# A change to a kernel

A Trainium2 kernel in Tile for eight cores. Each change is traced through the code before it is run; then its result is given, and at the end why.

## The inputs

From the reference program:

~~~python
kernel_name = 'mk_seq_postln_d1_jaxref_r4_94e149'
~~~

The reference program's inputs, by name, type and shape, before any split over the cores:

~~~text
L0_attn_x: bfloat16 [16, 1024, 256]
L0_attn_qW: bfloat16 [4, 64, 64]
L0_attn_qb: bfloat16 [4, 64]
L0_attn_kW: bfloat16 [4, 64, 64]
L0_attn_kb: bfloat16 [4, 64]
L0_attn_vW: bfloat16 [4, 64, 64]
L0_attn_vb: bfloat16 [4, 64]
L0_attn_oW: bfloat16 [4, 64, 64]
L0_attn_ob: bfloat16 [4, 64]
L0_attn_J: bfloat16 [256]
L0_ffn_router_w: bfloat16 [16, 256]
L0_ffn_correction_bias: bfloat16 [16]
L0_ffn_gate_w: bfloat16 [16, 256, 64]
L0_ffn_up_w: bfloat16 [16, 256, 64]
L0_ffn_down_w: bfloat16 [16, 64, 256]
L0_ffn_shared_gate_w: bfloat16 [512, 256]
L0_ffn_shared_up_w: bfloat16 [512, 256]
L0_ffn_shared_down_w: bfloat16 [256, 512]
~~~

## The kernel

This version passes the check below.

~~~python
import math
import numpy as np
import ml_dtypes
import concourse.bass as bass
import concourse.tile as tile
from concourse import mybir
BF = mybir.dt.bfloat16
F32 = mybir.dt.float32
I32 = mybir.dt.int32
AF = mybir.ActivationFunctionType
OP = mybir.AluOpType
AX = mybir.AxisListType
T = 1024
NB = 2
D = 256
def input_shard_spec():
    return {"L0_attn_x": (("core_a", "core_b", "hbm"), None, None)}
def _constants():
    f = np.zeros((128, 128 * (1 + 8 + 8 + 16) + 128), np.float32)
    ident = np.eye(128, dtype=np.float32)
    ns = np.zeros((128, 8, 128), np.float32)
    rb = np.zeros((128, 8, 128), np.float32)
    for i in range(8):
        for c in range(4):
            for d in range(16):
                ns[32 * c + d, i, 16 * i + d] = 1
                rb[16 * i + d, i, 32 * c + d] = 1
    ss = np.zeros((128, 4, 32), np.float32)
    sb = np.zeros((128, 4, 4, 128), np.float32)
    for g in range(4):
        for j in range(4):
            ss[32 * j + 16, g, 4 * g + j] = 1
            ss[32 * j + 16, g, 16 + 4 * g + j] = 1
            for q in range(4):
                sb[32 * q + 4 * g + j, q, g, 32 * j : 32 * j + 32] = 1
    return (
        np.concatenate(
            [ident, ns.reshape(128, -1), rb.reshape(128, -1), ss.reshape(128, -1), sb.reshape(128, -1)],
            axis=1,
        ).astype(ml_dtypes.bfloat16),
        ident,
    )
MIX = [[0, 1, 2, 3], [5, 0, 3, 6], [6, 7, 0, 1], [7, 2, 5, 0]]
BSIGN = np.array([[1, 1, 1, 1], [-1, 1, -1, 1], [-1, 1, 1, -1], [-1, -1, 1, 1]], np.float32)
def kernel(tc: tile.TileContext, ins: dict, outs: list) -> None:
    nc = tc.nc
    I = {k.replace("L0_", ""): v for k, v in ins.items()}
    x_in = I["attn_x"]
    out = outs[0]
    cb_np, id_np = _constants()
    cb_dram = nc.inline_tensor(cb_np, name="const_bf")
    id_dram = nc.inline_tensor(id_np, name="const_id")
    sg_dram = nc.inline_tensor(BSIGN, name="const_sign")
    from contextlib import ExitStack
    with ExitStack() as es:
        P1 = es.enter_context(tc.sbuf_pool(name="p1", bufs=1))
        P2 = es.enter_context(tc.sbuf_pool(name="p2", bufs=2))
        PP = es.enter_context(tc.sbuf_pool(name="pp", bufs=18))
        PB = es.enter_context(tc.tile_pool(name="big", bufs=3, space=bass.MemoryType.PSUM))
        PM = es.enter_context(tc.tile_pool(name="misc", bufs=2, space=bass.MemoryType.PSUM))
        DR = es.enter_context(tc.tile_pool(name="dram", bufs=2, space=bass.MemoryType.DRAM))
        def big():
            return PB.tile([128, 2, 512], F32, name="big")
        def misc():
            return PM.tile([128, 512], F32, name="misc")
        xtok = P1.tile([128, NB, 8, D], BF, name="xtok")
        for b in range(NB):
            for hf in range(2):
                (nc.sync if hf == 0 else nc.scalar).dma_start(
                    out=xtok[:, b, 4 * hf : 4 * hf + 4, :],
                    in_=x_in[b, 512 * hf : 512 * hf + 512, :].rearrange("(n p) c -> p n c", p=128),
                )
            if b == 0:
                const = P1.tile([128, cb_np.shape[1]], BF, name="const")
                nc.sync.dma_start(out=const[:], in_=cb_dram[:, :])
                wst = {}
                for m in ("k", "q", "v"):
                    wst[m] = P1.tile([128, 8, 64], BF, name="wst_" + m)
                    for hf in range(2):
                        (nc.scalar if hf == 0 else nc.gpsimd).dma_start(
                            out=wst[m][64 * hf : 64 * hf + 64, 0:4, :],
                            in_=I["attn_%sW" % m][:, :, :].rearrange("w d o -> d w o"),
                        )
                bst = P1.tile([4, 4, 64], BF, name="bst")
                for n, m in enumerate("qkvo"):
                    nc.gpsimd.dma_start(out=bst[:, n, :], in_=I["attn_%sb" % m][:, :])
                sgn = P1.tile([4, 4], F32, name="sgn")
                nc.gpsimd.dma_start(out=sgn[:], in_=sg_dram[:, :])
        ident = const[:, 0:128]
        o_ = 128
        NSEL = const[:, o_ : o_ + 1024].rearrange("p (i m) -> p i m", i=8)
        o_ += 1024
        RBC = const[:, o_ : o_ + 1024].rearrange("p (i m) -> p i m", i=8)
        o_ += 1024
        SSEL = const[:, o_ : o_ + 128].rearrange("p (g m) -> p g m", g=4)
        o_ += 128
        SBC = const[:, o_ : o_ + 2048].rearrange("p (q g m) -> p q g m", q=4, g=4)
        identf = P1.tile([128, 128], F32, name="identf")
        nc.sync.dma_start(out=identf[:], in_=id_dram[:, :])
        wq = P1.tile([128, 2, 4, 4, 32], BF, name="wq")
        wk = P1.tile([128, 2, 4, 4, 32], BF, name="wk")
        wv = P1.tile([128, 2, 4, 64], BF, name="wv")
        nc.gpsimd.memset(wk[:], 0.0)
        nc.gpsimd.memset(wq[:], 0.0)
        bl = P1.tile([4, 2, 4, 4, 32], BF, name="bl")
        nc.vector.memset(bl[:], 0.0)
        ones4 = P1.tile([4, 128], BF, name="ones4")
        nc.vector.memset(ones4[:], 1.0)
        V = [P1.tile([128, 8, 288], BF, name="V%d" % b) for b in range(NB)]
        for b in range(NB):
            nc.gpsimd.memset(V[b][:], 1.0)
        def build(m, dst, engs):
            nc.vector.tensor_scalar_mul(wst[m][:, 4:8, :], wst[m][:, 0:4, :], -1.0)
            n = 0
            for ci in range(4):
                h0 = 64 * (ci % 2)
                kc = ci // 2
                for co in range(4):
                    src = wst[m][h0 : h0 + 64, MIX[ci][co], :]
                    if m != "v":
                        s = src.rearrange("p (g d) -> p g d", g=4)
                        d = dst[h0 : h0 + 64, kc, :, co, 0:16]
                    else:
                        s = src
                        d = dst[h0 : h0 + 64, kc, co, :]
                    e = engs[n % len(engs)]
                    n += 1
                    if e is nc.scalar:
                        e.copy(d, s)
                    else:
                        e.tensor_copy(d, s)
        build("k", wk, [nc.vector, nc.scalar, nc.gpsimd])
        build("q", wq, [nc.vector, nc.scalar, nc.gpsimd])
        for co in range(4):
            nc.vector.tensor_scalar_mul(
                bl[:, :, :, co, 0:16],
                bst[:, 0:2, :].rearrange("p m (g d) -> p m g d", g=4),
                sgn[:, co : co + 1],
            )
        pb_ = misc()
        for m in range(2):
            for g in range(4):
                nc.tensor.matmul(
                    pb_[:, 4 * m + g : 4 * m + g + 1],
                    lhsT=bl[:, m, g, :, :].rearrange("p c d -> p (c d)"),
                    rhs=ones4[:, 0:1],
                    start=True,
                    stop=True,
                )
        bcol = P1.tile([128, 8], F32, name="bcol")
        nc.vector.tensor_copy(bcol[:], pb_[:, 0:8])
        blr = P1.tile([4, 2, 4, 64], BF, name="blr")
        for co in range(4):
            nc.vector.tensor_scalar_mul(blr[:, :, co, :], bst[:, 2:4, :], sgn[:, co : co + 1])
        pr_ = misc()
        nc.tensor.matmul(
            pr_[:], lhsT=ones4[:], rhs=blr[:].rearrange("p m c o -> p (m c o)"), start=True, stop=True
        )
        brow = P1.tile([128, 2, 256], F32, name="brow")
        nc.vector.tensor_copy(brow[:], pr_[:].rearrange("p (m o) -> p m o", m=2))
        xT = [P1.tile([128, 2, T], BF, name="xT%d" % b) for b in range(NB)]
        KT = [P1.tile([128, 4, T], BF, name="KT%d" % b) for b in range(NB)]
        QT = [P1.tile([128, 4, T], BF, name="QT%d" % b) for b in range(NB)]
        def xpose(b, hf, head):
            t = misc()
            tb = t[:].bitcast(BF).rearrange("p (k n) -> p k n", k=2)
            for i in range(4):
                for kc in range(2):
                    nc.tensor.transpose(
                        tb[:, kc, 128 * i : 128 * i + 128],
                        xtok[:, b, 4 * hf + i, 128 * kc : 128 * kc + 128],
                        ident,
                    )
            nc.vector.tensor_copy(xT[b][:, :, 512 * hf : 512 * hf + 512], tb)
        class Norm:
            pass
        def norm_begin(b, m, head):
            st = Norm()
            st.b, st.m, st.head = b, m, head
            st.qb = P1.tile([128, 8, 512], BF, name="qb")
            st.sq = P1.tile([128, 8, 512], BF, name="sq")
            st.w = wq if m == "q" else wk
            st.mi = 0 if m == "q" else 1
            return st
        def norm_proj(st, pair):
            t = big()
            for h in range(2):
                i = 2 * pair + h
                blk, g = i // 4, i % 4
                for kc in range(2):
                    nc.tensor.matmul(
                        t[:, h, :],
                        lhsT=st.w[:, kc, g, :, :].rearrange("p c d -> p (c d)"),
                        rhs=xT[st.b][:, kc, 512 * blk : 512 * blk + 512],
                        start=(kc == 0),
                        stop=(kc == 1),
                    )
            for h in range(2):
                i = 2 * pair + h
                g = i % 4
                col = bcol[:, 4 * st.mi + g : 4 * st.mi + g + 1]
                nc.vector.tensor_scalar_add(st.qb[:, i, :], t[:, h, :], col)
                if st.head:
                    nc.scalar.activation(st.sq[:, i, :], t[:, h, :], AF.Square, bias=col)
                else:
                    nc.gpsimd.tensor_tensor(st.sq[:, i, :], st.qb[:, i, :], st.qb[:, i, :], op=OP.mult)
        def newton(y, v, iters, pool, tag, last=None):
            sh = list(v.shape)
            vh = pool.tile(sh, F32, name=tag + "_vh")
            t = pool.tile(sh, F32, name=tag + "_t")
            nc.vector.tensor_scalar(
                y.bitcast(I32), v.bitcast(I32), -0.5, 1597463007.0, op0=OP.mult, op1=OP.add
            )
            nc.vector.tensor_scalar_mul(vh[:], v, -0.5)
            for k in range(iters):
                nc.vector.tensor_tensor(t[:], y, y, op=OP.mult)
                nc.vector.tensor_tensor(t[:], t[:], vh[:], op=OP.mult)
                dst = last if (last is not None and k == iters - 1) else y
                nc.vector.scalar_tensor_tensor(dst, t[:], 1.5, y, op0=OP.add, op1=OP.mult)
        def norm_sum(st):
            n2 = misc()
            for i in range(8):
                nc.tensor.matmul(n2[:], lhsT=NSEL[:, i, :], rhs=st.sq[:, i, :], start=(i == 0), stop=(i == 7))
            v = P1.tile([128, 512], F32, name="nv")
            y = P1.tile([128, 512], F32, name="ny")
            st.r = P1.tile([128, 512], BF, name="nr")
            nc.vector.tensor_scalar_add(v[:], n2[:], 1e-6)
            newton(y[:], v[:], 2, P1, "nn", last=st.r[:])
        def norm_mul(st, pair):
            t = big()
            dst = QT[st.b] if st.m == "q" else KT[st.b]
            for h in range(2):
                i = 2 * pair + h
                nc.tensor.matmul(t[:, h, :], lhsT=RBC[:, i, :], rhs=st.r[:], start=True, stop=True)
            for h in range(2):
                i = 2 * pair + h
                blk, g = i // 4, i % 4
                nc.vector.tensor_tensor(
                    dst[:, g, 512 * blk : 512 * blk + 512], st.qb[:, i, :], t[:, h, :], op=OP.mult
                )
        def vproj(b, pr):
            t = misc()
            for h in range(2):
                st = 2 * pr + h
                for kc in range(2):
                    nc.tensor.matmul(
                        t[:, 256 * h : 256 * h + 256],
                        lhsT=xT[b][:, kc, 128 * st : 128 * st + 128],
                        rhs=wv[:, kc, :, :].rearrange("p c o -> p (c o)"),
                        start=(kc == 0),
                        stop=(kc == 1),
                    )
            for h in range(2):
                st = 2 * pr + h
                nc.vector.tensor_tensor(
                    V[b][:, st, 0:272].rearrange("p (h d) -> p h d", d=17)[:, :, 0:16],
                    t[:, 256 * h : 256 * h + 256].rearrange("p (h d) -> p h d", d=16),
                    brow[:, 0, :].rearrange("p (h d) -> p h d", d=16),
                    op=OP.add,
                )
        def proj_pieces(b, head):
            ps = []
            ps.append(lambda: xpose(b, 0, head))
            ps.append(lambda: xpose(b, 1, head))
            for m in ("k", "q"):
                box = {}
                def beg(m=m, box=box):
                    box["s"] = norm_begin(b, m, head)
                    norm_proj(box["s"], 0)
                ps.append(beg)
                for pr in range(1, 4):
                    ps.append(lambda pr=pr, box=box: norm_proj(box["s"], pr))
                ps.append(lambda box=box: norm_sum(box["s"]))
                for pr in range(4):
                    ps.append(lambda pr=pr, box=box: norm_mul(box["s"], pr))
            for pr in range(4):
                ps.append(lambda pr=pr: vproj(b, pr))
            return ps
        pro = proj_pieces(0, True)
        for p in pro[:-4]:
            p()
        build("v", wv, [nc.gpsimd, nc.vector])
        for p in pro[-4:]:
            p()
        wo = P1.tile([128, 4, 256], BF, name="wo")
        wg = P1.tile([128, 2, 1536], BF, name="wg")
        wu = P1.tile([128, 2, 1536], BF, name="wu")
        wd = P1.tile([128, 12, 256], BF, name="wd")
        rw = P1.tile([128, 2, 16], F32, name="rw")
        cbias = P1.tile([128, 16], F32, name="cbias")
        def late_weights():
            ps = []
            def loads():
                nc.gpsimd.memset(wo[:], 0.0)
                ost = P1.tile([16, 4, 8, 64], BF, name="ost", tag="qb")
                for g in range(4):
                    nc.sync.dma_start(
                        out=ost[:, g, 0:4, :],
                        in_=I["attn_oW"][:, 16 * g : 16 * g + 16, :].rearrange("w d o -> d w o"),
                    )
                for kc in range(2):
                    for w, nm in ((wg, "gate"), (wu, "up")):
                        nc.sync.dma_start(
                            out=w[:, kc, 0:1024].rearrange("p (e h) -> p e h", e=16),
                            in_=I["ffn_%s_w" % nm][:, 128 * kc : 128 * kc + 128, :].rearrange("e p h -> p e h"),
                        )
                nc.sync.dma_start(
                    out=wd[:, 0:8, :],
                    in_=I["ffn_down_w"][:, :, :].rearrange("(k e) h c -> (e h) k c", e=2),
                )
                return ost
            box = {}
            def p0():
                box["ost"] = loads()
                sst = P1.tile([128, 3, 4, 256], BF, name="sst", tag="sq")
                nc.sync.dma_start(
                    out=sst[:, 0], in_=I["ffn_shared_gate_w"][:, :].rearrange("(n p) c -> p n c", p=128)
                )
                nc.sync.dma_start(
                    out=sst[:, 1], in_=I["ffn_shared_up_w"][:, :].rearrange("(n p) c -> p n c", p=128)
                )
                nc.sync.dma_start(
                    out=sst[:, 2].rearrange("p a c -> p (a c)").rearrange("p (n s) -> p n s", n=2),
                    in_=I["ffn_shared_down_w"][:, :].rearrange("(n p) s -> p n s", p=128),
                )
                rst = P1.tile([16, 256], BF, name="rst")
                nc.sync.dma_start(out=rst[:], in_=I["ffn_router_w"][:, :])
                cst = P1.tile([128, 16], BF, name="cst")
                nc.sync.dma_start(
                    out=cst[:], in_=I["ffn_correction_bias"][:].unsqueeze(0).partition_broadcast(128)
                    if False
                    else bass_bcast(I["ffn_correction_bias"], 128, 16)
                )
                box.update(sst=sst, rst=rst, cst=cst)
            ps.append(p0)
            def p1():
                ost = box["ost"]
                nc.gpsimd.tensor_scalar(ost[:, :, 4:8, :], ost[:, :, 0:4, :], -1.0, 0.0, op0=OP.mult, op1=OP.add)
                for ci in range(4):
                    for co in range(4):
                        nc.gpsimd.tensor_copy(
                            wo[32 * ci : 32 * ci + 16, :, 64 * co : 64 * co + 64], ost[:, :, MIX[ci][co], :]
                        )
                nc.gpsimd.tensor_copy(cbias[:], box["cst"][:])
            ps.append(p1)
            def tr(which, half):
                sst = box["sst"]
                t = misc()
                tb = t[:].bitcast(BF)
                if which < 2:
                    dst = (wg, wu)[which]
                    for kc in range(2):
                        for i in range(2):
                            n = 2 * half + i
                            nc.tensor.transpose(
                                tb[:, 256 * kc + 128 * i : 256 * kc + 128 * i + 128],
                                sst[:, which, n, 128 * kc : 128 * kc + 128],
                                ident,
                            )
                    nc.vector.tensor_copy(
                        dst[:, :, 1024 + 256 * half : 1024 + 256 * half + 256],
                        tb[:, 0:512].rearrange("p (k n) -> p k n", k=2),
                    )
                else:
                    src = sst[:, 2].rearrange("p a c -> p (a c)").rearrange("p (n s) -> p n s", n=2)
                    for i in range(2):
                        ch = 2 * half + i
                        for n in range(2):
                            nc.tensor.transpose(
                                tb[:, 256 * i + 128 * n : 256 * i + 128 * n + 128],
                                src[:, n, 128 * ch : 128 * ch + 128],
                                ident,
                            )
                    nc.vector.tensor_scalar_mul(
                        wd[:, 8 + 2 * half : 10 + 2 * half, :],
                        tb[:, 0:512].rearrange("p (k n) -> p k n", k=2),
                        0.5,
                    )
            for which in range(3):
                for half in range(2):
                    ps.append(lambda which=which, half=half: tr(which, half))
            def rt():
                t = misc()
                tb = t[:].bitcast(BF)
                for kc in range(2):
                    nc.tensor.transpose(
                        tb[:, 16 * kc : 16 * kc + 16], box["rst"][:, 128 * kc : 128 * kc + 128], ident[0:16, 0:16]
                    )
                nc.vector.tensor_copy(rw[:], tb[:, 0:32].rearrange("p (k e) -> p k e", k=2))
            ps.append(rt)
            return ps
        def bass_bcast(h, p, n):
            a = h[:]
            return bass.AP(tensor=a.tensor, offset=a.offset, ap=[[0, p], [1, n]])
        class Blk:
            pass
        def attn_units(b, t0, TB):
            nsc = 512 // TB
            U = 8 // nsc
            B = Blk()
            B.b, B.t0, B.TB = b, t0, TB
            B.P = {}
            B.O = P2.tile([128, 4, TB], BF, name="O")
            def unit(g, u):
                tl = [big(), big()]
                for s in range(nsc):
                    sc = nsc * u + s
                    for j in range(4):
                        nc.tensor.matmul(
                            tl[j // 2][:, j % 2, s * TB : (s + 1) * TB],
                            lhsT=KT[b][32 * j : 32 * j + 32, g, 128 * sc : 128 * sc + 128],
                            rhs=QT[b][32 * j : 32 * j + 32, g, t0 : t0 + TB],
                            start=True,
                            stop=True,
                        )
                for k in range(2):
                    p = PP.tile([128, 2, 512], BF, name="P")
                    nc.scalar.activation(p[:], tl[k][:], AF.Exp, scale=0.25)
                    B.P[(g, u, k)] = p
            def burst(g):
                av = misc()
                for sc in range(8):
                    u, s = sc // nsc, sc % nsc
                    for j in range(4):
                        h = 4 * j + g
                        nc.tensor.matmul(
                            av[32 * j : 32 * j + 32, 0:TB],
                            lhsT=V[b][:, sc, 17 * h : 17 * h + 32],
                            rhs=B.P[(g, u, j // 2)][:, j % 2, s * TB : (s + 1) * TB],
                            start=(sc == 0),
                            stop=(sc == 7),
                        )
                nc.vector.tensor_copy(B.O[:, g, :], av[:, 0:TB])
            B.units = [(g, u) for g in range(4) for u in range(U)]
            B.U = U
            B.unit, B.burst = unit, burst
            return B
        def post_pieces(B):
            b, t0, TB = B.b, B.t0, B.TB
            nq = TB // 128
            ps = []
            S = Blk()
            def sums():
                cs = misc()
                for q in range(nq):
                    for g in range(4):
                        nc.tensor.matmul(
                            cs[32 * q : 32 * q + 32, 0:128],
                            lhsT=SSEL[:, g, :],
                            rhs=B.O[:, g, 128 * q : 128 * q + 128],
                            start=(g == 0),
                            stop=(g == 3),
                        )
                S.rc = P2.tile([128, 128], BF, name="rc")
                with nc.allow_low_precision(reason="softmax denominators, used in bf16"):
                    nc.vector.reciprocal(S.rc[0 : 32 * nq, :], cs[0 : 32 * nq, 0:128])
                S.On = P1.tile([128, 4, TB], BF, name="On")
            ps.append(sums)
            def bc(g):
                t = misc()
                for q in range(nq):
                    nc.tensor.matmul(
                        t[:, 128 * q : 128 * q + 128],
                        lhsT=SBC[0 : 32 * nq, q, g, :],
                        rhs=S.rc[0 : 32 * nq, :],
                        start=True,
                        stop=True,
                    )
                nc.vector.tensor_tensor(S.On[:, g, :], B.O[:, g, :], t[:, 0:TB], op=OP.mult)
            for g in range(4):
                ps.append(lambda g=g: bc(g))
            def ln_stats(y, mv, i):
                st = P2.tile([128, 6], F32, name="bst6")
                nc.vector.bn_stats(st[:], y)
                nc.vector.bn_aggr(mv[:, i, :], st[:])
            def ln_rstd(mv, n, tag):
                v = P2.tile([128, n], F32, name=tag + "v")
                y = P2.tile([128, n], F32, name=tag + "y")
                nc.vector.tensor_scalar_add(v[:], mv[:, 0:n, 1], 1e-5)
                newton(y[:], v[:], 3, P2, tag)
                return y
            def oproj(pr):
                if pr == 0:
                    S.y = P1.tile([128, 4, 256], F32, name="y1", tag="qb")
                    S.mv = P2.tile([128, 4, 2], F32, name="mv1")
                n = min(2, nq)
                t = misc()
                for i in range(n):
                    tt = 2 * pr + i
                    xt = (t0 // 128) + tt
                    xb = P2.tile([128, 256], F32, name="xb")
                    nc.gpsimd.tensor_tensor(xb[:], xtok[:, b, xt, :], brow[:, 1, :], op=OP.add)
                    for g in range(4):
                        nc.tensor.matmul(
                            t[:, 256 * i : 256 * i + 256],
                            lhsT=S.On[:, g, 128 * tt : 128 * tt + 128],
                            rhs=wo[:, g, :],
                            start=(g == 0),
                            stop=(g == 3),
                        )
                    nc.vector.tensor_tensor(S.y[:, tt, :], t[:, 256 * i : 256 * i + 256], xb[:], op=OP.add)
                    ln_stats(S.y[:, tt, :], S.mv, tt)
            for pr in range(max(1, nq // 2)):
                ps.append(lambda pr=pr: oproj(pr))
            def ln1():
                S.x1 = P1.tile([128, 4, 256], F32, name="x1")
                r = ln_rstd(S.mv, nq, "l1")
                for tt in range(nq):
                    nc.vector.tensor_scalar(
                        S.x1[:, tt, :], S.y[:, tt, :], S.mv[:, tt, 0:1], r[:, tt : tt + 1],
                        op0=OP.subtract, op1=OP.mult,
                    )
            ps.append(ln1)
            FB = min(256, TB)
            for f in range(TB // FB):
                ps += ffn_pieces(S, b, t0 + f * FB, f * FB // 128, FB, ln_stats, ln_rstd)
            return ps
        blk_no = [0]
        def ffn_pieces(S, b, t0, tt0, FB, ln_stats, ln_rstd):
            nt = FB // 128
            nch = 512 // FB
            F = Blk()
            ps = []
            def xt():
                t = misc()
                for kc in range(2):
                    for i in range(nt):
                        nc.tensor.transpose(
                            t[:, FB * kc + 128 * i : FB * kc + 128 * i + 128],
                            S.x1[:, tt0 + i, 128 * kc : 128 * kc + 128],
                            identf[:],
                        )
                F.xb = P2.tile([128, 2, FB], BF, name="x1Tb")
                F.xf = P1.tile([128, 2, FB], F32, name="x1Tf", tag="ny")
                tv = t[:, 0 : 2 * FB].rearrange("p (k n) -> p k n", k=2)
                nc.vector.tensor_copy(F.xb[:], tv)
                nc.vector.tensor_copy(F.xf[:], tv)
                F.h = P2.tile([128, 12, FB], BF, name="h")
            ps.append(xt)
            def router():
                n = nt
                t = misc()
                for i in range(n):
                    for kc in range(2):
                        nc.tensor.matmul(
                            t[:, 16 * i : 16 * i + 16],
                            lhsT=F.xf[:, kc, 128 * i : 128 * i + 128],
                            rhs=rw[:, kc, :],
                            start=(kc == 0),
                            stop=(kc == 1),
                        )
                R = lambda nm, sh: P1.tile([128] + sh, F32, name="r_" + nm)
                G = nc.vector
                s = R("s", [n, 16])
                sb = R("sb", [n, 16])
                nc.scalar.activation(s[:].rearrange("p n e -> p (n e)"), t[:, 0 : 16 * n], AF.Exp, scale=-1.0)
                G.tensor_scalar_add(s[:], s[:], 1.0)
                G.reciprocal(s[:], s[:])
                G.tensor_tensor(sb[:], s[:], cbias[:].unsqueeze(1).to_broadcast([128, n, 16]), op=OP.add)
                q = sb[:].rearrange("p n (g e) -> p (n g) e", g=4)
                mx = R("mx", [4 * n, 2])
                sm = R("sm", [4 * n, 2])
                gs = R("gs", [4 * n])
                g2 = R("g2", [4 * n])
                G.tensor_tensor(mx[:], q[:, :, 0:2], q[:, :, 2:4], op=OP.max)
                G.tensor_tensor(sm[:], q[:, :, 0:2], q[:, :, 2:4], op=OP.add)
                G.tensor_tensor(gs[:], mx[:, :, 0], mx[:, :, 1], op=OP.add)
                G.tensor_tensor(g2[:], sm[:, :, 0], sm[:, :, 1], op=OP.max)
                G.tensor_tensor(gs[:], gs[:], g2[:], op=OP.max)
                gt = R("gt", [n, 4, 4])
                eq = R("eq", [n, 4, 4])
                gv = gs[:].rearrange("p (n g) -> p n g", g=4)
                other = gv.unsqueeze(2).to_broadcast([128, n, 4, 4])
                mine = gv.unsqueeze(3).to_broadcast([128, n, 4, 4])
                G.tensor_tensor(gt[:], other, mine, op=OP.is_gt)
                G.tensor_tensor(eq[:], other, mine, op=OP.is_equal)
                G.tensor_tensor(eq[:], eq[:], tri[:].unsqueeze(1).to_broadcast([128, n, 4, 4]), op=OP.mult)
                G.tensor_tensor(gt[:], gt[:], eq[:], op=OP.add)
                rk = R("rk", [n, 4])
                G.reduce_sum(rk[:], gt[:], axis=AX.X)
                G.tensor_scalar(rk[:], rk[:], 1.5, -1e30, op0=OP.is_gt, op1=OP.mult)
                mk = R("mk", [n, 16])
                G.tensor_tensor(
                    mk[:].rearrange("p n (g e) -> p n g e", g=4),
                    sb[:].rearrange("p n (g e) -> p n g e", g=4),
                    rk[:].unsqueeze(3).to_broadcast([128, n, 4, 4]),
                    op=OP.add,
                )
                t8 = R("t8", [n, 8])
                rep = R("rep", [n, 16])
                for i in range(n):
                    G.max(t8[:, i, :], mk[:, i, :])
                G.tensor_copy(t8[:, :, 4:8], t8[:, :, 0:4])
                for i in range(n):
                    G.match_replace(rep[:, i, :], t8[:, i, :], mk[:, i, :], 1e30)
                G.tensor_tensor(rep[:], rep[:], mk[:], op=OP.not_equal)
                G.tensor_tensor(s[:], s[:], rep[:], op=OP.mult)
                ws = R("ws", [n])
                G.reduce_sum(ws[:], s[:], axis=AX.X)
                G.tensor_scalar_add(ws[:], ws[:], 1e-20)
                G.reciprocal(ws[:], ws[:])
                G.tensor_scalar_mul(ws[:], ws[:], 0.5)
                G.tensor_tensor(s[:], s[:], ws[:].unsqueeze(2).to_broadcast([128, n, 16]), op=OP.mult)
                t2 = misc()
                for i in range(n):
                    nc.tensor.transpose(t2[0:16, 128 * i : 128 * i + 128], s[:, i, :], identf[:])
                ct = P2.tile([16, FB], BF, name="ct")
                G.tensor_copy(ct[:], t2[0:16, 0:FB])
                cd = DR.tile([16, 256], BF, name="cd")
                nc.sync.dma_start(out=cd[:, 0:FB], in_=ct[:])
                F.cb = P1.tile([128, 8, FB], BF, name="cb", tag="sq")
                a = cd[:, 0:FB]
                for e1 in range(2):
                    nc.sync.dma_start(
                        out=F.cb[64 * e1 : 64 * e1 + 64, :, :],
                        in_=bass.AP(
                            tensor=a.tensor, offset=a.offset + 256 * e1, ap=[[0, 64], [512, 8], [1, FB]]
                        ),
                    )
            ps.append(router)
            def chunk(c0):
                t = big()
                for half, w in ((0, wg), (1, wu)):
                    for i in range(nch):
                        c = c0 + i
                        for kc in range(2):
                            nc.tensor.matmul(
                                t[:, half, FB * i : FB * i + FB],
                                lhsT=w[:, kc, 128 * c : 128 * c + 128],
                                rhs=F.xb[:, kc, :],
                                start=(kc == 0),
                                stop=(kc == 1),
                            )
                th = P2.tile([128, 512], F32, name="th")
                a = P2.tile([128, 512], F32, name="a")
                nc.scalar.activation(th[:], t[:, 0, :], AF.Tanh, scale=0.5)
                nc.vector.scalar_tensor_tensor(a[:], th[:], 1.0, t[:, 0, :], op0=OP.add, op1=OP.mult)
                hv = F.h[:, c0 : c0 + nch, :].rearrange("p c n -> p (c n)")
                nc.vector.tensor_tensor(hv, a[:], t[:, 1, :], op=OP.mult)
                if c0 < 8:
                    nc.gpsimd.tensor_tensor(
                        hv, hv, F.cb[:, c0 : c0 + nch, :].rearrange("p c n -> p (c n)"), op=OP.mult
                    )
            for c0 in list(range(8, 12, nch)) + list(range(0, 8, nch)):
                ps.append(lambda c0=c0: chunk(c0))
            def down():
                t = misc()
                F.y = P1.tile([128, 2, 256], F32, name="y2", tag="nv")
                F.mv = P2.tile([128, 2, 2], F32, name="mv2")
                order = list(range(8, 12)) + list(range(8))
                for i in range(nt):
                    for n, c in enumerate(order):
                        nc.tensor.matmul(
                            t[:, 256 * i : 256 * i + 256],
                            lhsT=F.h[:, c, 128 * i : 128 * i + 128],
                            rhs=wd[:, c, :],
                            start=(n == 0),
                            stop=(n == 11),
                        )
                    nc.vector.tensor_tensor(
                        F.y[:, i, :], t[:, 256 * i : 256 * i + 256], S.x1[:, tt0 + i, :], op=OP.add
                    )
                    ln_stats(F.y[:, i, :], F.mv, i)
            ps.append(down)
            def fin():
                r = ln_rstd(F.mv, nt, "l2")
                o = P2.tile([128, nt, 256], BF, name="o")
                for i in range(nt):
                    nc.vector.tensor_scalar(
                        o[:, i, :], F.y[:, i, :], F.mv[:, i, 0:1], r[:, i : i + 1],
                        op0=OP.subtract, op1=OP.mult,
                    )
                every = DR.tile([128, 8, nt * 256], BF, name="every")
                with tc.collective(replica_groups=[list(range(8))], shared_outs=[every[:]], sems=1) as cc:
                    (recv,) = cc.sems
                    inc = cc.remote_dma_broadcast_einops(
                        every[:], o[:].rearrange("p n c -> p (n c)"), remote_sem=recv, repeat="R p f -> S p R f"
                    )
                    cc.wait_inc(recv, 16, acquire=[every[:]])
                dst = out[:, :, :].rearrange("(r b) t c -> b r t c", b=2)[b]
                for i in range(nt):
                    nc.sync.dma_start(
                        out=dst[:, t0 + 128 * i : t0 + 128 * i + 128, :].rearrange("r p c -> p r c"),
                        in_=every[:].rearrange("p r (n c) -> p r n c", n=nt)[:, :, i, :],
                    )
            ps.append(fin)
            return ps
        tri = P1.tile([128, 4, 4], F32, name="tri")
        nc.gpsimd.memset(tri[:], 0.0)
        for i in range(1, 4):
            nc.gpsimd.memset(tri[:, i, 0:i], 1.0)
        blocks = [(0, 0, 512), (0, 512, 512), (1, 0, 512), (1, 512, 512)]
        pend = late_weights() + proj_pieces(1, False)
        i1 = len(pend)
        prevB = None
        carry = None
        for (b, t0, TB) in blocks:
            if b == 1 and not getattr(nc, "_x", None):
                pass
            B = attn_units(b, t0, TB)
            if b == 1 or True:
                pass
            n = len(B.units)
            done = 0
            for k, (g, u) in enumerate(B.units):
                B.unit(g, u)
                if u == min(1, B.U - 1):
                    if g > 0:
                        B.burst(g - 1)
                    elif carry is not None:
                        carry.burst(3)
                        pend = post_pieces(carry) + pend
                        carry = None
                want = math.ceil(len(pend) * 1.0 / max(1, n - k - 1)) if pend else 0
                if carry is None:
                    for _ in range(want):
                        if pend:
                            pend.pop(0)()
            while pend:
                pend.pop(0)()
            carry = B
        carry.burst(3)
        for p in post_pieces(carry):
            p()
~~~

## The check

Each version is built for the chip and then run in the instruction-level simulator with its race detector on. The run must end, and the outputs must be finite and agree with the reference within bounds. A version can fail by a data race, a semaphore race, a deadlock, NaN or inf, wrong values, a read of memory that it has not written, or a refusal by the build. The simulator fills memory that was never written with NaN and refuses most reads of bytes that still belong to an earlier tile. Tile gives a tile its slot at its first write; tiles of one tag take their slots in the order in which the code first writes them, while other ready work may be reordered; a deadlock over slots is found when the kernel is built.

## Change 1, to the kernel above

~~~diff
--- before.py
+++ after.py
@@ -64,28 +64,42 @@
         def misc():
             return PM.tile([128, 512], F32, name="misc")
         xtok = P1.tile([128, NB, 8, D], BF, name="xtok")
-        for b in range(NB):
-            for hf in range(2):
-                (nc.sync if hf == 0 else nc.scalar).dma_start(
-                    out=xtok[:, b, 4 * hf : 4 * hf + 4, :],
-                    in_=x_in[b, 512 * hf : 512 * hf + 512, :].rearrange("(n p) c -> p n c", p=128),
-                )
-            if b == 0:
-                const = P1.tile([128, cb_np.shape[1]], BF, name="const")
-                nc.sync.dma_start(out=const[:], in_=cb_dram[:, :])
-                wst = {}
-                for m in ("k", "q", "v"):
-                    wst[m] = P1.tile([128, 8, 64], BF, name="wst_" + m)
-                    for hf in range(2):
-                        (nc.scalar if hf == 0 else nc.gpsimd).dma_start(
-                            out=wst[m][64 * hf : 64 * hf + 64, 0:4, :],
-                            in_=I["attn_%sW" % m][:, :, :].rearrange("w d o -> d w o"),
-                        )
-                bst = P1.tile([4, 4, 64], BF, name="bst")
-                for n, m in enumerate("qkvo"):
-                    nc.gpsimd.dma_start(out=bst[:, n, :], in_=I["attn_%sb" % m][:, :])
-                sgn = P1.tile([4, 4], F32, name="sgn")
-                nc.gpsimd.dma_start(out=sgn[:], in_=sg_dram[:, :])
+        def load_x(b, hf, eng):
+            eng.dma_start(
+                out=xtok[:, b, 4 * hf : 4 * hf + 4, :],
+                in_=x_in[b, 512 * hf : 512 * hf + 512, :].rearrange("(n p) c -> p n c", p=128),
+            )
+        wst = {}
+        for m in ("k", "q", "v"):
+            wst[m] = P1.tile([128, 8, 64], BF, name="wst_" + m)
+        bst = P1.tile([4, 4, 64], BF, name="bst")
+        sgn = P1.tile([4, 4], F32, name="sgn")
+        const = P1.tile([128, cb_np.shape[1]], BF, name="const")
+        identf = P1.tile([128, 128], F32, name="identf")
+        def load_w(m, hf, eng):
+            eng.dma_start(
+                out=wst[m][64 * hf : 64 * hf + 64, 0:4, :],
+                in_=I["attn_%sW" % m][:, :, :].rearrange("w d o -> d w o"),
+            )
+        load_x(0, 0, nc.sync)
+        load_w("k", 0, nc.scalar)
+        load_w("k", 1, nc.scalar)
+        nc.sync.dma_start(out=const[:, 0:128], in_=cb_dram[:, 0:128])
+        load_x(0, 1, nc.sync)
+        load_w("q", 0, nc.scalar)
+        load_w("q", 1, nc.scalar)
+        for n, m in enumerate("qkvo"):
+            nc.sync.dma_start(out=bst[:, n, :], in_=I["attn_%sb" % m][:, :])
+        nc.scalar.dma_start(out=sgn[:], in_=sg_dram[:, :])
+        nc.sync.dma_start(out=const[:, 128:2176], in_=cb_dram[:, 128:2176])
+        load_w("v", 0, nc.scalar)
+        load_w("v", 1, nc.scalar)
+        nc.sync.dma_start(out=const[:, 2176:], in_=cb_dram[:, 2176:])
+        nc.sync.dma_start(out=identf[:], in_=id_dram[:, :])
+        load_x(1, 0, nc.sync)
+        load_x(1, 1, nc.sync)
+        epsc = P1.tile([128, 1], F32, name="epsc")
+        nc.vector.memset(epsc[:], 1e-6)
         ident = const[:, 0:128]
         o_ = 128
         NSEL = const[:, o_ : o_ + 1024].rearrange("p (i m) -> p i m", i=8)
@@ -95,8 +109,6 @@
         SSEL = const[:, o_ : o_ + 128].rearrange("p (g m) -> p g m", g=4)
         o_ += 128
         SBC = const[:, o_ : o_ + 2048].rearrange("p (q g m) -> p q g m", q=4, g=4)
-        identf = P1.tile([128, 128], F32, name="identf")
-        nc.sync.dma_start(out=identf[:], in_=id_dram[:, :])
         wq = P1.tile([128, 2, 4, 4, 32], BF, name="wq")
         wk = P1.tile([128, 2, 4, 4, 32], BF, name="wk")
         wv = P1.tile([128, 2, 4, 64], BF, name="wv")
@@ -107,8 +119,6 @@
         ones4 = P1.tile([4, 128], BF, name="ones4")
         nc.vector.memset(ones4[:], 1.0)
         V = [P1.tile([128, 8, 288], BF, name="V%d" % b) for b in range(NB)]
-        for b in range(NB):
-            nc.gpsimd.memset(V[b][:], 1.0)
         def build(m, dst, engs):
             nc.vector.tensor_scalar_mul(wst[m][:, 4:8, :], wst[m][:, 0:4, :], -1.0)
             n = 0
@@ -131,6 +141,8 @@
                         e.tensor_copy(d, s)
         build("k", wk, [nc.vector, nc.scalar, nc.gpsimd])
         build("q", wq, [nc.vector, nc.scalar, nc.gpsimd])
+        for b in range(NB):
+            nc.gpsimd.memset(V[b][:], 1.0)
         for co in range(4):
             nc.vector.tensor_scalar_mul(
                 bl[:, :, :, co, 0:16],
@@ -174,36 +186,39 @@
             nc.vector.tensor_copy(xT[b][:, :, 512 * hf : 512 * hf + 512], tb)
         class Norm:
             pass
-        def norm_begin(b, m, head):
+        def combo(st, i):
+            g = 2 * st.gp + i // 4
+            return g, "kq"[(i // 2) % 2], i % 2
+        def norm_begin(b, gp, head):
             st = Norm()
-            st.b, st.m, st.head = b, m, head
+            st.b, st.gp, st.head = b, gp, head
             st.qb = P1.tile([128, 8, 512], BF, name="qb")
             st.sq = P1.tile([128, 8, 512], BF, name="sq")
-            st.w = wq if m == "q" else wk
-            st.mi = 0 if m == "q" else 1
             return st
         def norm_proj(st, pair):
             t = big()
             for h in range(2):
-                i = 2 * pair + h
-                blk, g = i // 4, i % 4
+                g, m, blk = combo(st, 2 * pair + h)
+                w = wk if m == "k" else wq
                 for kc in range(2):
                     nc.tensor.matmul(
                         t[:, h, :],
-                        lhsT=st.w[:, kc, g, :, :].rearrange("p c d -> p (c d)"),
+                        lhsT=w[:, kc, g, :, :].rearrange("p c d -> p (c d)"),
                         rhs=xT[st.b][:, kc, 512 * blk : 512 * blk + 512],
                         start=(kc == 0),
                         stop=(kc == 1),
                     )
-            for h in range(2):
-                i = 2 * pair + h
-                g = i % 4
-                col = bcol[:, 4 * st.mi + g : 4 * st.mi + g + 1]
-                nc.vector.tensor_scalar_add(st.qb[:, i, :], t[:, h, :], col)
-                if st.head:
-                    nc.scalar.activation(st.sq[:, i, :], t[:, h, :], AF.Square, bias=col)
-                else:
-                    nc.gpsimd.tensor_tensor(st.sq[:, i, :], st.qb[:, i, :], st.qb[:, i, :], op=OP.mult)
+            g, m, blk = combo(st, 2 * pair)
+            mi = 1 if m == "k" else 0
+            col = bcol[:, 4 * mi + g : 4 * mi + g + 1]
+            qv = st.qb[:, 2 * pair : 2 * pair + 2, :]
+            sv = st.sq[:, 2 * pair : 2 * pair + 2, :]
+            if st.head:
+                nc.scalar.activation(qv, t[:], AF.Identity, bias=col)
+                nc.vector.tensor_tensor(sv, qv, qv, op=OP.mult)
+            else:
+                nc.vector.tensor_scalar_add(qv, t[:], col)
+                nc.gpsimd.tensor_tensor(sv, qv, qv, op=OP.mult)
         def newton(y, v, iters, pool, tag, last=None):
             sh = list(v.shape)
             vh = pool.tile(sh, F32, name=tag + "_vh")
@@ -221,23 +236,23 @@
             n2 = misc()
             for i in range(8):
                 nc.tensor.matmul(n2[:], lhsT=NSEL[:, i, :], rhs=st.sq[:, i, :], start=(i == 0), stop=(i == 7))
-            v = P1.tile([128, 512], F32, name="nv")
             y = P1.tile([128, 512], F32, name="ny")
             st.r = P1.tile([128, 512], BF, name="nr")
-            nc.vector.tensor_scalar_add(v[:], n2[:], 1e-6)
-            newton(y[:], v[:], 2, P1, "nn", last=st.r[:])
+            nc.scalar.activation(y[:], n2[:], AF.Ln, bias=epsc[:])
+            nc.scalar.activation(st.r[:], y[:], AF.Exp, scale=-0.5)
         def norm_mul(st, pair):
             t = big()
-            dst = QT[st.b] if st.m == "q" else KT[st.b]
             for h in range(2):
                 i = 2 * pair + h
                 nc.tensor.matmul(t[:, h, :], lhsT=RBC[:, i, :], rhs=st.r[:], start=True, stop=True)
-            for h in range(2):
-                i = 2 * pair + h
-                blk, g = i // 4, i % 4
-                nc.vector.tensor_tensor(
-                    dst[:, g, 512 * blk : 512 * blk + 512], st.qb[:, i, :], t[:, h, :], op=OP.mult
-                )
+            g, m, blk = combo(st, 2 * pair)
+            dst = KT[st.b] if m == "k" else QT[st.b]
+            nc.vector.tensor_tensor(
+                dst[:, g, :],
+                st.qb[:, 2 * pair : 2 * pair + 2, :].rearrange("p a n -> p (a n)"),
+                t[:].rearrange("p a n -> p (a n)"),
+                op=OP.mult,
+            )
         def vproj(b, pr):
             t = misc()
             for h in range(2):
@@ -258,30 +273,33 @@
                     brow[:, 0, :].rearrange("p (h d) -> p h d", d=16),
                     op=OP.add,
                 )
-        def proj_pieces(b, head):
+        def norm_pieces(b, gp, head):
             ps = []
-            ps.append(lambda: xpose(b, 0, head))
-            ps.append(lambda: xpose(b, 1, head))
-            for m in ("k", "q"):
-                box = {}
-                def beg(m=m, box=box):
-                    box["s"] = norm_begin(b, m, head)
-                    norm_proj(box["s"], 0)
-                ps.append(beg)
-                for pr in range(1, 4):
-                    ps.append(lambda pr=pr, box=box: norm_proj(box["s"], pr))
-                ps.append(lambda box=box: norm_sum(box["s"]))
-                for pr in range(4):
-                    ps.append(lambda pr=pr, box=box: norm_mul(box["s"], pr))
+            box = {}
+            def beg():
+                box["s"] = norm_begin(b, gp, head)
+                norm_proj(box["s"], 0)
+            ps.append(beg)
+            for pr in range(1, 4):
+                ps.append(lambda pr=pr: norm_proj(box["s"], pr))
+            ps.append(lambda: norm_sum(box["s"]))
             for pr in range(4):
-                ps.append(lambda pr=pr: vproj(b, pr))
+                ps.append(lambda pr=pr: norm_mul(box["s"], pr))
             return ps
-        pro = proj_pieces(0, True)
-        for p in pro[:-4]:
+        def v_pieces(b):
+            return [lambda pr=pr: vproj(b, pr) for pr in range(4)]
+        xpose(0, 0, True)
+        xpose(0, 1, True)
+        for p in norm_pieces(0, 0, True):
             p()
-        build("v", wv, [nc.gpsimd, nc.vector])
-        for p in pro[-4:]:
-            p()
+        early = [lambda: build("v", wv, [nc.gpsimd])] + v_pieces(0) + norm_pieces(0, 1, False)
+        def proj_b1():
+            return (
+                [lambda: xpose(1, 0, False), lambda: xpose(1, 1, False)]
+                + norm_pieces(1, 0, False)
+                + v_pieces(1)
+                + norm_pieces(1, 1, False)
+            )
         wo = P1.tile([128, 4, 256], BF, name="wo")
         wg = P1.tile([128, 2, 1536], BF, name="wg")
         wu = P1.tile([128, 2, 1536], BF, name="wu")
@@ -645,7 +663,7 @@
                 ps.append(lambda c0=c0: chunk(c0))
             def down():
                 t = misc()
-                F.y = P1.tile([128, 2, 256], F32, name="y2", tag="nv")
+                F.y = P1.tile([128, 2, 256], F32, name="y2")
                 F.mv = P2.tile([128, 2, 2], F32, name="mv2")
                 order = list(range(8, 12)) + list(range(8))
                 for i in range(nt):
@@ -689,19 +707,18 @@
         nc.gpsimd.memset(tri[:], 0.0)
         for i in range(1, 4):
             nc.gpsimd.memset(tri[:, i, 0:i], 1.0)
-        blocks = [(0, 0, 512), (0, 512, 512), (1, 0, 512), (1, 512, 512)]
-        pend = late_weights() + proj_pieces(1, False)
-        i1 = len(pend)
-        prevB = None
+        blocks = [(b, t0, 256) for b in range(NB) for t0 in range(0, T, 256)]
         carry = None
-        for (b, t0, TB) in blocks:
-            if b == 1 and not getattr(nc, "_x", None):
-                pass
+        pend = []
+        for bi, (b, t0, TB) in enumerate(blocks):
             B = attn_units(b, t0, TB)
-            if b == 1 or True:
-                pass
+            if bi == 0:
+                pend = early
+                late = late_weights() + proj_b1()
+            if bi == 1:
+                pend = pend + late
             n = len(B.units)
-            done = 0
+            lim = [n, 3 * n][bi == 1]
             for k, (g, u) in enumerate(B.units):
                 B.unit(g, u)
                 if u == min(1, B.U - 1):
@@ -711,14 +728,16 @@
                         carry.burst(3)
                         pend = post_pieces(carry) + pend
                         carry = None
-                want = math.ceil(len(pend) * 1.0 / max(1, n - k - 1)) if pend else 0
-                if carry is None:
-                    for _ in range(want):
-                        if pend:
-                            pend.pop(0)()
-            while pend:
-                pend.pop(0)()
+                left = n - k - 1
+                if bi == 0:
+                    left = max(1, left - n // 2)
+                if bi in (1, 2):
+                    left += n * (3 - bi) * 0.7
+                want = math.ceil(len(pend) / max(1, left)) if carry is None else 0
+                for _ in range(want):
+                    if pend:
+                        pend.pop(0)()
             carry = B
         carry.burst(3)
-        for p in post_pieces(carry):
+        for p in pend + post_pieces(carry):
             p()
~~~

### Trace

1. Hunks in order.
- Loads: `load_x`, `load_w` split across sync and scalar; `const` arrives in three column ranges (0:128, 128:2176, 2176:); new `epsc` [128,1].
- The memset of `V[b]` moves after `build("q")`.
- Norm: `combo` groups by g pair (`gp`); each `big` tile is handled by one two-bank instruction; `Identity` on ScalarE for the head; tag `nv` is removed; Newton is replaced by `Ln` and `Exp`.
- `proj_pieces` becomes `norm_pieces`, `v_pieces`, `early` and `proj_b1`; `build("v")` is deferred.
- `y2` gets its own tag.
- Blocks become eight of TB=256; `late` joins `pend` at bi=1; the per-block drain `while pend` is gone.

2. Loads. `const` columns: 128 + 1024 + 1024 = 2176, then 128 + 2048 = 4352 total. The three ranges tile the tensor. `wst` halves 0:4 are written for both hf, before `build` negates them into 4:8. `epsc` is memset before `norm_sum`. All of `xtok`, four quarters, is loaded. These close on those lines.

3. `V` memset. `vproj` writes columns 0:272 in 17-wide heads, leaving the ones column. It is called only from `early`, after the memset in program order, so the ones survive underneath. `build("v")` is piece 0 of `early`, ahead of the four vprojs.

4. Norm indexing. For gp=0: i=0,1 give g=0,'k',blk 0,1; i=2,3 give g=0,'q'; i=4..7 give g=1. A pair shares g and m, so `col` and `dst[:, g, :]` (1024 columns against 2x512) agree. `mi` is 1 for k, matching the old `0 if m == "q" else 1`. `NSEL`/`RBC` use i only as a slot, so regrouping is harmless. The VectorE multiply takes one PSUM input, `t`, and one SBUF input, `qb`; the Trainium skill's PSUM page allows at most one tensor input from PSUM, so it is legal. `Ln` then `Exp(-0.5·)` is rsqrt of a positive sum plus 1e-6. No fault here.

5. bi=0: is KT/QT for g=2 written before unit k=8 reads it? `early` has 1+4+9 = 14 pieces; n = 16 units, U=4. left−8 at k=0 is 7, want 2; k=1: 12/6 → 2; and so on; k=5: 4/2 → 2; k=6: left 9−8=1, 2 → 2. `pend` is empty after k=6, before k=8. `burst(0)` falls at k=5, and the vprojs are done by k=2. Closed.

6. bi=1: which pieces run first? `pend = pend + late` gives 0 + 33 (9 late-weight pieces, then 2+9+4+9 = 24). At k=0 `carry` is set, so want = 0. At k=1, `carry.burst(3)` and `pend = post_pieces(carry) + pend`. Post for TB=256: sums, 4 bc, 1 oproj, ln1, then xt, router, 6 chunks, down, fin = 17. They stand before the 33. left = 14 + 22.4 = 36.4, want = ceil(50/36.4) = 2. So `oproj`, the sixth piece, runs at k=3.

7. `oproj` uses `rhs=wo[:, g, :]`. The only writers of `wo` are `nc.gpsimd.memset(wo[:], 0.0)` in `loads()` (late p0) and the copies in p1, which stand at indices 17 and 18, popped at k=9 and k=10. Does any earlier line write `wo`? None; `late_weights()` called at bi=0 only returns closures. So block 0's post reads `wo`, then `cbias`, `rw`, `wg`, `wu`, `wd`, before their first writes in the program. The removed `while pend` drain was what put the writers first. This is a real fault: a read with no earlier writer, on a tile whose slot is given only at its first write.

8. Next: what remains when bi=1 ends? Two pops per trip from k=1 to k=14: 50 → 22 (k=14: 24/23.4 → 2). At k=15 left = 22.4, 22/22.4 → 1, leaving 21. Popped: 29 = 17 post + 12 late: 9 weight pieces, 2 xposes, and `beg` of `norm_pieces(1, 0)`. So `st.qb` and `st.sq` for batch 1 have been first-written and their other pieces remain.

9. bi=2, k=1: `pend = post_pieces(carry) + pend` puts 17 post pieces ahead of the remaining `norm_proj` 1..3, `norm_sum` and `norm_mul`. Post's `S.y` has `tag="qb"` in P1 with bufs=1. Its first write in `oproj` needs the slot of `st.qb`, whose last readers are the `norm_mul` instructions, still later in the code. Can the scheduler lift those ahead? `norm_mul` needs `t = big()`; the chunks' `big()` tiles of this post are first written earlier in code order, and tiles of one tag keep that order. The chunk matmuls read `F.xb`, which comes from `S.x1`, which comes from `S.y`. Likewise `norm_sum`'s `misc()` follows `xt`'s `misc()`, which also needs `S.x1`. The loop is: `S.y` waits for `st.qb`; `st.qb` waits for `norm_mul`; `norm_mul` waits for the chunk's `big`; the chunk waits for `S.y`. No reordering breaks it. `F.cb` on tag `sq` waits behind this loop.

10. Remaining places. PP has 18 slots; a group uses 4 units x 2 = 8 P tiles, and at a burst 8+4 = 12 are live, so it fits. `SSEL` and `rc` with nq=2 use partitions 0:64 on both sides. `cd` rows of 256 match FB=256. Nothing more.

11. Weighing. Two faults stand: weights read before any write (step 7), and a slot cycle on tag `qb` (step 9). The slot cycle is certain on every schedule and is found while the kernel is built, before a simulator could report unwritten bytes. How the builder treats step 7's reader of `wo` is not on the page. The forecast is a deadlock at build, with the unwritten read as the alternative.

Verdict before the run: it deadlocks (chance of passing: 3 in 100).

### Result

The version deadlocked.

~~~text
concourse.bass_interp.DeadlockException: Deadlock detected!
Tile xb_2330 (needed by I-2331, InstTensorTensor from kernel.py::510) is waiting for a slot of tag 'xb' (without tag= or offset=, a tile's tag is its name) of pool 'p2' (bufs=2); all of that tag's slots are held by xb_1613, xb_1623.
Tile y1_1610 (needed by I-1619, InstTensorTensor from kernel.py::519) is waiting for a slot of tag 'qb' of pool 'p1' (bufs=1); all of that tag's slots are held by qb_1482.
If the tiles on a line above must be live at the same time, raise bufs= for their tag or give some of them another tag.
Core 0, ins I-1621, InstBNStats from kernel.py::492 deadlocked waiting for instruction I-1619, InstTensorTensor from kernel.py::519 to complete in instruction I-1621
Core 0, ins I-1622, InstBNStatsAggregate from kernel.py::493 deadlocked waiting for instruction I-1621, InstBNStats from kernel.py::492 to complete in instruction I-1622
Core 0, ins I-1625, InstMatmult from kernel.py::512 deadlocked waiting for instruction I-1619, InstTensorTensor from kernel.py::519 to complete in instruction I-1625
Core 0, ins I-1626, InstMatmult from kernel.py::512 deadlocked waiting for instruction I-1619, InstTensorTensor from kernel.py::519 to complete in instruction I-1626
Core 0, ins I-1626, InstMatmult from kernel.py::512 deadlocked waiting for instruction I-1625, InstMatmult from kernel.py::512 to start in instruction I-1626
Core 0, ins I-1627, InstMatmult from kernel.py::512 deadlocked waiting for instruction I-1626, InstMatmult from kernel.py::512 to start in instruction I-1627
Core 0, ins I-1629, InstTensorTensor from kernel.py::519 deadlocked waiting 
~~~

## Trying a fix

Step 9 found this cycle: `y1_1610` is block 1's `S.y`, needed by I-1619, and `qb_1482` is likely batch 1's first `st.qb`. `S.y` and `F.cb` get tags of their own. Step 7's writers must also precede block 0's post pieces. The message is cut.

~~~diff
--- before.py
+++ after.py
@@ -500,5 +500,5 @@
             def oproj(pr):
                 if pr == 0:
-                    S.y = P1.tile([128, 4, 256], F32, name="y1", tag="qb")
+                    S.y = P1.tile([128, 4, 256], F32, name="y1")
                     S.mv = P2.tile([128, 4, 2], F32, name="mv1")
                 n = min(2, nq)
@@ -627,5 +627,5 @@
                 cd = DR.tile([16, 256], BF, name="cd")
                 nc.sync.dma_start(out=cd[:, 0:FB], in_=ct[:])
-                F.cb = P1.tile([128, 8, FB], BF, name="cb", tag="sq")
+                F.cb = P1.tile([128, 8, FB], BF, name="cb")
                 a = cd[:, 0:FB]
                 for e1 in range(2):
@@ -715,5 +715,5 @@
             if bi == 0:
                 pend = early
-                late = late_weights() + proj_b1()
+                late = proj_b1()
             if bi == 1:
                 pend = pend + late
@@ -727,5 +727,6 @@
                     elif carry is not None:
                         carry.burst(3)
-                        pend = post_pieces(carry) + pend
+                        weights = late_weights() if bi == 1 else []
+                        pend = weights + post_pieces(carry) + pend
                         carry = None
                 left = n - k - 1
~~~

Post pieces no longer wait for an open norm group, and the nine weight pieces now precede block 0's `oproj`. Recounted pops leave 21, 10 and 0 pieces after blocks 1, 2 and 3, so batch 1 is ready at bi=4. The new tags add 8 KiB per partition, while TB=256 and the removed Newton tiles free about 10 KiB net of `y2`. A value fault hidden so far is the remaining risk. Chance of passing: 88 in 100.

The patched version passed the check.

The run confirms that the cycle over slots is gone and that block 0's post pieces find their weights written; it was not run on a chip. No hunk was tested alone, so the `cb` tag and the weights' order are not each proven. The patch cures both faults. It costs 8 KiB per partition, since `y1` and `cb` no longer share the slots of `qb` and `sq`; `ost` and `sst` still do. Nothing asserts that `pend` is empty before bi=4 reads batch 1's projections.

## Why change 1 failed

The rule comes from the check's statement: a tile takes its slot at its first write, and tiles of one tag are first written in code order. With `bufs=1`, the next tile of the tag cannot be written ahead of the last reader of the one before it.

Before the change `want` emptied `pend` inside each block, so no norm was open when a post ran, and the late weights were written in block 0, ahead of the first post.

On a chip. The build stops while the instructions are being ordered, so no program exists and nothing reaches a chip.

The trace in hindsight. The forecast was right. Steps 8 and 9 decided it; 29 popped and 21 left recount correctly. A second cycle, on `sq`, is not in the printed message, and no run shows one. Step 9's loop runs through `S.y`, and the first matmuls of `down`, over chunks 8 to 11, do not read `F.cb`.

Step 7's order is real: block 0's `oproj` precedes every writer of `wo`. The patched version lacks it, since `late_weights()` now stands ahead of block 0's post pieces at bi=1; no run shows what that read alone would give.

False steps:
- Step 7, "The removed `while pend` drain was what put the writers first": `late_weights()` was queued for block 0, and `want` at k=30 of 32 already popped everything left.
- Step 3, "called only from `early`": `proj_b1` calls `v_pieces(1)` too, also after the memset.
- Step 10, "`SSEL` and `rc` with nq=2 use partitions 0:64 on both sides": `SSEL[:, g, :]` spans 128; it is `SBC[0:64]` that pairs with `rc`.

To carry over. When a change lets queued pieces outlive their block, list every tag on which they hold all the slots open. Check whether pieces now placed ahead first write a tile of that tag before the last reader of the held one, and whether that reader must itself wait for those pieces. Check in the same pass that weight loads still precede their first use.
